# A change to a kernel

A Trainium2 kernel in raw Bass. Each change is traced through the code before it is run; then its result is given, and at the end why.

## The inputs

From the reference program:

~~~python
kernel_name = 'mk_adaln_d1_jaxref_r8_6dfbe1'
~~~

The reference program's inputs, by name, type and shape:

~~~text
L0_attn_x: float32 [4, 512, 128]
L0_attn_Wqkv: float32 [384, 128]
L0_attn_bqkv: float32 [384]
L0_attn_gq: float32 [128]
L0_attn_gk: float32 [128]
L0_attn_Wout: float32 [128, 128]
L0_attn_bout: float32 [128]
L0_attn_gout: float32 [128]
L0_ffn_w_router: float32 [8, 128]
L0_ffn_w_gate: float32 [8, 256, 128]
L0_ffn_w_up: float32 [8, 256, 128]
L0_ffn_w_down: float32 [8, 128, 256]
L0_ffn_ln_gamma: float32 [128]
L0_ffn_ln_beta: float32 [128]
L0_c: float32 [4, 128]
L0_wmod: float32 [128, 768]
~~~

## The kernel

This version passes the check below. Parts that the changes do not touch are left out, as marked.

~~~python
import concourse.bass as bass
from concourse import mybir
from contextlib import ExitStack
P = 128
B, L, D = 4, 512, 128
NT = L // P
TOKENS = B * L
TT = TOKENS // P
H, DH = 16, 8
NE, FF, TOPK = 8, 256, 2
FB = FF // P
RMS_EPS = 1.1920929e-07
LIN_EPS = 1e-06
LN_EPS = 1e-05
THETA = 10000.0
REGION = TOKENS + P
DEAD_ROW = NE * REGION
TILES = TOPK * TT + NE - 1
STAGES = 4
RING = 12
Y_RING = 8
GROUP = 4
TAB = -(-TILES // GROUP) * GROUP
REC = D + 2
W_ALL = 2 * FF + FB * D
W_RING = 3
W_POOL = 5
SKIP = 1 << 20
LOW = 32
SEL = LOW + B
C_ID = 0
C_BLK = C_ID + P
C_HEAD = C_BLK + D
C_UP = C_HEAD + H
C_EXP = C_UP + P
C_BASE = C_EXP + NE
C_COS = C_BASE + NE
C_SIN = C_COS + NT * DH
C_ALL = C_SIN + NT * DH
R_SEL = 0
R_TILE = R_SEL + B * P
R_ALL = R_TILE + TAB * NE
V_BQKV, V_BOUT, V_GQ, V_GK, V_GOUT, V_GAMMA, V_BETA, V_ALL = 0, 384, 512, 640, 768, 896, 1024, 1152
W_QKV, W_OUT, W_ROUTER, W_ATT = 0, 3 * D, 4 * D, 4 * D + NE
def adaln_block(nc, x, watt, wexp, wmod, cond, vecs, consts, rows, dests, out):
# ... lines 46 to 50 left out
    ALU = mybir.AluOpType
    ACT = mybir.ActivationFunctionType
    AX = mybir.AxisListType
    sorted_rows = nc.dram_tensor("sorted_rows", [DEAD_ROW + P, REC], F32).ap()
    expert_rows = nc.dram_tensor("expert_rows", [TOPK * TOKENS, D], F32).ap()
# ... lines 56 to 59 left out
    with ctx:
        def sb(name, shape, dt=F32):
            return ctx.enter_context(nc.sbuf_tensor(name, shape, dt))
        def sem(name):
            return ctx.enter_context(nc.semaphore(name))
        x_sb = sb("x_sb", [P, TT, D])
        cst = sb("cst", [P, C_ALL])
        row_sb = sb("row_sb", [SEL, R_ALL])
# ... lines 68 to 70 left out
        bias_in = sb("bias_in", [LOW + 1, 4 * D])
        bias_parts = sb("bias_parts", [LOW + 1, 4 * D], F32R)
        ones_r = sb("ones_r", [LOW + 1, P], F32R)
        watt_sb = sb("watt_sb", [P, W_ATT])
        wq_hi = sb("wq_hi", [P, 3 * D], F32R)
        wq_lo = sb("wq_lo", [P, 3 * D], F32R)
        wmod_sb = sb("wmod_sb", [P, 6 * D])
        cond_sb = sb("cond_sb", [P, B])
        scond = sb("scond", [P, SEL])
        ones16 = sb("ones16", [P, P], BF16)
        up16 = sb("up16", [P, P], BF16)
        neg_half = sb("neg_half", [P, NT])
        half_pair = sb("half_pair", [P, NT, 2])
        rope_c = sb("rope_c", [P, NT, 2 * D])
        rope_s = sb("rope_s", [P, NT, 2 * D])
        mcol = sb("mcol", [P, 2, 2, B])
        mod4 = sb("mod4", [SEL, 4, D])
# ... lines 88 to 91 left out
        sel_r = sb("sel_r", [SEL, B, P], F32R)
# ... lines 93 to 157 left out
        before = sb("before", [1, TAB])
# ... lines 159 to 161 left out
        w_in = sb("w_in", [P, W_RING, W_ALL])
        w_high = sb("w_high", [P, NE, W_ALL], F32R)
# ... lines 164 to 180 left out
        ta_ps, tb_ps, v_ps, n_ps, m_ps, w_ps = [ctx.enter_context(nc.psum_tensor(f"bank{i}", [P, 512], F32)) for i in range(6)]
        qk_ps = ctx.enter_context(nc.psum_tensor("qk_ps", [P, NT, 2, D], F32))
        VK, DEN = 0, 160
        LG, RK, CNT = 0, 64, 128
        xT_bank, g_bank, hT_bank, y_bank = (ta_ps, tb_ps), (v_ps, n_ps), (m_ps, w_ps), (qk_ps[:, 0:2], qk_ps[:, 2:4])
        s = {n: sem(n) for n in (
            "ld_x0 ld_x1 ld_x2 ld_x3 ld_cst ld_gqk ld_vec ld_bias ld_cond ld_mod ld_att ld_rows ld_dest "
            "bias_zero bias_hi bias_ok onesr_ok wq_hi_ok wq_ok scond0 scond_ok sel_r_ok ones_ok up_ok exp_ok rope_ok vone_ok "
            "modcol_ps mcol_ok mod4_ps mod4_ok row_step row_parts_ok modbc_ps modbc_ok beta_ps beta_ok "
            "moments1 ve1_ok rs1_ok nm1_ok z_ok zT_ps hf_ok hT_hi_ok hT_ok qkv_ps v_ok qk_ok ssq_ok msq_ok rqk_ok "
            "ra_ok rot_ok kf_ok qT_ps qfT_ok vk_ps kv_ok res_ps den_ok rden_ok attn_ok aT_ps attnT_ok o_ps o_ok "
            "oss_ok oms_ok ors_ok og_ok x2_ok moments2 ve2_ok rs2_ok nm2_ok z2_ok h2T_ps h2T_ok h2c_ok h2_ok dup_ok "
            "lg_ps choose_step gap_ok tanh_ok sel_ok selsum_ok carry_ok carry16_ok rank_ps "
            "pos_ok posk_ok slot_ok pad_ok pad_dest_ok scat0 scat1 "
            "cnt_ps cnt_ok nt_ok table_step tab_ok pads_out w_hi w_lo w_hi2 w_lo2 "
            "xT_ps xT_hi xT_ok gu_ps gact_ok hid_ok hidT_ps hidT_hi hidT_ok y_ps yrow_ok "
            "xb_ok ysum_ok moments3 ve3_ok rs3_ok nm3_ok z3_ok fin_ok res_ok").split()}
        ld_w = [sem(f"ld_w{q}") for q in range(W_RING)]
        ld_tile = [sem(f"ld_tile{q}") for q in range(RING)]
        y_out = [sem(f"y_out{q}") for q in range(Y_RING)]
        ld_y = [sem(f"ld_y{b}") for b in range(B)]
        stored = sem("stored")
        block = ctx.enter_context(nc.Block())
        ident = cst[:, C_ID:C_ID + P]
        def pipeline(count, stages):
            for n in range(count + max(k for k, _ in stages)):
                for k, stage in stages:
                    if 0 <= n - k < count:
                        stage(n - k)
        def followed(stage, then, item=0):
            def both(b):
                stage(b)
                if b == item:
                    then()
            return both
        def table_values(engine, entries, max_val):
            _, values = nc.values_load_multi_w_load_instructions(
                entries, engines=[engine], min_val=0, max_val=max_val,
                skip_runtime_bounds_check_because="the entries are within this range by the arithmetic that makes them")
            return values
        @block.sync
        def _(sp):
            sp.dma_start(x_sb[:, 0:NT, :], x_v[:, 0:NT, :]).then_inc(s["ld_x0"], 16)
            sp.dma_start(cst[:], consts).then_inc(s["ld_cst"], 16)
            sp.dma_start(gqk[:], vecs[:, V_GQ:V_GQ + 2 * D].to_broadcast([P, 2 * D])).then_inc(s["ld_gqk"], 16)
            sp.dma_start(watt_sb[:], watt).then_inc(s["ld_att"], 16)
            for b in range(1, B):
                sp.dma_start(x_sb[:, b * NT:(b + 1) * NT, :], x_v[:, b * NT:(b + 1) * NT, :]).then_inc(s[f"ld_x{b}"], 16)
            sp.dma_start(dest_sb[:], dests).then_inc(s["ld_dest"], 16)
            for e in range(NE):
                if e >= W_RING:
                    sp.wait_ge(s["w_lo"], e - W_RING + 1)
                sp.dma_start(w_in[:, e % W_RING], wexp[:, e]).then_inc(ld_w[e % W_RING], 16)
            sp.wait_ge(s["pad_dest_ok"], 1)
            sp.dma_start(sorted_rows[DEAD_ROW:DEAD_ROW + P, :], pad[:]).then_inc(s["pads_out"], 16)
            sp.wait_ge(s["cnt_ok"], 1)
            for e in range(NE):
                if e % GROUP == 0:
                    counts = table_values(mybir.EngineType.SP, cnt_i[0:1, e:e + GROUP], TOKENS)
                sp.dma_start(sorted_rows[bass.ds(counts[e % GROUP] + e * REGION, P), :], pad[:]).then_inc(s["pads_out"], 16)
            sp.wait_ge(s["tab_ok"], 1)
            sp.wait_ge(s["pads_out"], 16 * (NE + 1))
            sp.wait_ge(s["scat0"], 16 * NT * TOPK * 2)
            sp.wait_ge(s["scat1"], 16 * NT * TOPK * 2)
            for j in range(TILES):
                q = j % RING
                if j % GROUP == 0:
                    first_rows = table_values(mybir.EngineType.SP, tile_tab[0:1, 1, j:j + GROUP], DEAD_ROW)
                if j >= RING:
                    last = j - RING
                    sp.wait_ge(s["xT_ps"], last + 1)
                    sp.wait_ge(s["hid_ok"], last + 1)
                    sp.wait_ge(y_out[last % Y_RING], 16 * (last // Y_RING + 1))
                sp.dma_start(xt[:, q, :], sorted_rows[bass.ds(first_rows[j % GROUP], P), :]).then_inc(ld_tile[q], 16)
            for q in range(Y_RING):
                sp.wait_ge(y_out[q], 16 * len(range(q, TILES, Y_RING)))
            for b in range(B):
                for k in range(TOPK):
                    sp.dma_start(yk[b][:, k], rows_v[:, k, b * NT:(b + 1) * NT, :]).then_inc(ld_y[b], 16)
            for b in range(B):
                sp.wait_ge(s["res_ok"], b + 1)
                sp.dma_start(out_v[:, b * NT:(b + 1) * NT, :], res[b]).then_inc(stored, 16)
            sp.wait_ge(stored, 16 * B)
        @block.scalar
        def _(act):
            act.dma_start(cond_sb[:], cond).then_inc(s["ld_cond"], 16)
            act.dma_start(wmod_sb[:], wmod).then_inc(s["ld_mod"], 16)
            act.wait_ge(s["bias_zero"], 1)
            for first in (0, LOW):
                act.dma_start(bias_in[first:first + 1, :], vecs[:, V_BQKV:V_BQKV + 4 * D]).then_inc(s["ld_bias"], 16)
            act.dma_start(vec_sb[:], vecs[:, V_GOUT:V_ALL].to_broadcast([SEL, 3 * D])).then_inc(s["ld_vec"], 16)
            act.dma_start(row_sb[:], rows).then_inc(s["ld_rows"], 16)
            act.wait_ge(s["ld_cond"], 16)
            act.wait_ge(s["scond0"], 1)
            nc.scalar.activation(scond[:, 0:B], cond_sb[:], ACT.Silu)
            nc.scalar.activation(scond[:, LOW:LOW + B], cond_sb[:], ACT.Silu).then_inc(s["scond_ok"], 1)
            act.wait_ge(s["ld_att"], 16)
            nc.scalar.copy(wq_hi[:], watt_sb[:, W_QKV:W_QKV + 3 * D]).then_inc(s["wq_hi_ok"], 1)
            act.wait_ge(s["mod4_ps"], 1)
            nc.scalar.copy(mod4[:].rearrange("b r d -> b (r d)"), n_ps[0:SEL, :]).then_inc(s["mod4_ok"], 1)
            def norm(b):
                act.wait_ge(s["nm1_ok"], b + 1)
                if b >= 2:
                    act.wait_ge(s["zT_ps"], b - 1)
                for i in range(NT):
                    last = nc.scalar.activation(z[:, b % 2, i], x_sb[:, b * NT + i, :], ACT.Identity,
                                                bias=nm1[:, b, i:i + 1], scale=rs1[:, b, i:i + 1])
                last.then_inc(s["z_ok"], 1)
            def modulate(b):
                act.wait_ge(s["zT_ps"], b + 1)
                act.wait_ge(s["mcol_ok"], 2)
                if b >= 1:
                    act.wait_ge(s["hT_ok"], b)
# ... lines 294 to 296 left out
                if b >= 2:
                    act.wait_ge(s["qkv_ps"], 2 * (b - 1))
                nc.scalar.copy(hT_hi[:, b % 2], h_f[:]).then_inc(s["hT_hi_ok"], 1)
            def qk_back(half):
                def stage(b):
                    act.wait_ge(s["qkv_ps"], 2 * b + half + 1)
                    if b >= 2:
                        act.wait_ge(s["ra_ok"], 2 * (b - 2) + half + 1)
                        act.wait_ge(s["ssq_ok"], 2 * (b - 2) + half + 1)
                    t = slice(2 * half, 2 * half + 2)
                    nc.scalar.copy(qk_sb[:, b % 2, t], qk_ps[:, t]).then_inc(s["qk_ok"], 1)
                return stage
            def squares(half):
                def stage(b):
                    act.wait_ge(s["qk_ok"], 2 * b + half + 1)
                    if b >= 1:
                        act.wait_ge(s["ssq_ok"], 2 * b)
                    for i in (2 * half, 2 * half + 1):
                        for j in range(2):
                            last = nc.scalar.activation(sq_junk[:, 2 * i + j], qk_sb[:, b % 2, i, j, :], ACT.Square,
                                                        accum_out=ssq[:, b, i, j:j + 1])
                    last.then_inc(s["ssq_ok"], 1)
                return stage
            def v_back(b):
                act.wait_ge(s["qkv_ps"], 2 * b + 2)
                act.wait_ge(s["vone_ok"], 1)
                if b >= 2:
                    act.wait_ge(s["vk_ps"], b - 1)
                nc.scalar.copy(v_sb[:, b % 2, :, 0:D], v_ps[:].rearrange("p (t d) -> p t d", d=D)).then_inc(s["v_ok"], 1)
            def keys(b):
# ... lines 327 to 332 left out
                last.then_inc(s["kf_ok"], 1)
            def queries(b):
                act.wait_ge(s["qT_ps"], b + 1)
                if b >= 2:
                    act.wait_ge(s["res_ps"], b - 1)
                nc.scalar.activation(qfT[:, b % 2], ta_ps[:], ACT.Relu).then_inc(s["qfT_ok"], 1)
            def attn_back(b):
                act.wait_ge(s["aT_ps"], b + 1)
                if b >= 2:
                    act.wait_ge(s["o_ps"], b - 1)
                nc.scalar.copy(attnT[:, b % 2], tb_ps[:]).then_inc(s["attnT_ok"], 1)
            def out_back(b):
                act.wait_ge(s["o_ps"], b + 1)
                if b >= 2:
                    act.wait_ge(s["og_ok"], b - 1)
                nc.scalar.copy(o_sb[:, b % 2].rearrange("p t d -> p (t d)"), n_ps[:]).then_inc(s["o_ok"], 1)
            def out_squares(b):
                act.wait_ge(s["o_ok"], b + 1)
                if b >= 1:
                    act.wait_ge(s["oss_ok"], b)
                for i in range(NT):
                    last = nc.scalar.activation(o_junk[:, i], o_sb[:, b % 2, i], ACT.Square, accum_out=oss[:, b, i:i + 1])
                last.then_inc(s["oss_ok"], 1)
            def norm2(b):
                act.wait_ge(s["nm2_ok"], b + 1)
                if b >= 2:
# ... lines 359 to 363 left out
                last.then_inc(s["z2_ok"], 1)
            def modulate2(b):
                act.wait_ge(s["h2T_ps"], b + 1)
                if b >= 2:
                    act.wait_ge(s["lg_ps"], b - 1)
                nc.scalar.activation(h2T[:, b % 2], tb_ps[:], ACT.Identity, bias=mcol[:, 1, 0, b:b + 1],
                                     scale=mcol[:, 1, 1, b:b + 1]).then_inc(s["h2T_ok"], 1)
            def repeat_row(b):
                act.wait_ge(s["h2_ok"], b + 1)
                nc.scalar.copy(rec[:, b % 2, :, 1, 0:D], rec[:, b % 2, :, 0, 0:D]).then_inc(s["dup_ok"], 1)
            def router_tanh(b):
                act.wait_ge(s["gap_ok"], 2 * b + 2)
                nc.scalar.activation(tanh_gap[:], gap[:], ACT.Tanh, scale=0.5).then_inc(s["tanh_ok"], 1)
            def modulation_rows():
                for b, ps in enumerate((w_ps, n_ps, tb_ps, m_ps)):
                    act.wait_ge(s["modbc_ps"], b + 1)
                    nc.scalar.copy(mod_bc[:, b], ps[:].rearrange("p (r d) -> p r d", d=D)).then_inc(s["modbc_ok"], 1)
            pipeline(B, [(4, attn_back), (2, norm), (3, v_back), (5, repeat_row), (3, keys), (4, out_back), (4, out_squares),
                         (3, queries), (5, router_tanh), (2, followed(modulate, modulation_rows)), (2, qk_back(0)),
                         (2, squares(0)), (4, norm2), (2, qk_back(1)), (4, modulate2), (2, squares(1))])
            for e in range(W_POOL, NE):
                act.wait_ge(ld_w[e % W_RING], 16 * (e // W_RING + 1))
                nc.scalar.copy(w_high[:, e], w_in[:, e % W_RING]).then_inc(s["w_hi2"], 1)
            act.wait_ge(s["beta_ps"], 1)
            nc.scalar.copy(beta_bc[:].rearrange("p b d -> p (b d)"), tb_ps[:]).then_inc(s["beta_ok"], 1)
            def x_high(j):
                act.wait_ge(s["xT_ps"], j + 1)
                if j >= 2:
                    act.wait_ge(s["gu_ps"], j - 1)
                nc.scalar.copy(xT[:, j % 2, 0, :], xT_bank[j % 2][:, 0:P]).then_inc(s["xT_hi"], 1)
            def gate(j):
                act.wait_ge(s["gu_ps"], j + 1)
                if j >= 2:
                    act.wait_ge(s["hid_ok"], j - 1)
                nc.scalar.activation(gact[:, j % 2, :], g_bank[j % 2][:, 0:FF], ACT.Silu).then_inc(s["gact_ok"], 1)
            def hid_high(j):
                act.wait_ge(s["hidT_ps"], j + 1)
                if j >= 2:
                    act.wait_ge(s["y_ps"], j - 1)
                nc.scalar.copy(hidT[:, j % 2, 0, :], hT_bank[j % 2][:, 0:FF]).then_inc(s["hidT_hi"], 1)
            def y_back(j):
                act.wait_ge(s["y_ps"], j + 1)
                if j >= Y_RING:
                    act.wait_ge(y_out[j % Y_RING], 16 * (j // Y_RING))
                nc.scalar.copy(yrow[:, j % Y_RING, :], y_bank[j % 2][:, 0, 0]).then_inc(s["yrow_ok"], 1)
            pipeline(TILES, [(STAGES, y_back), (0, x_high), (1, gate), (2, hid_high)])
            for b in range(B):
# ... lines 411 to 419 left out
        def _(pool):
            g = nc.gpsimd
            g.memset(bias_in[:], 0.0).then_inc(s["bias_zero"], 1)
            g.memset(scond[:], 0.0).then_inc(s["scond0"], 1)
            g.memset(neg_half[:], -0.5).then_inc(s["exp_ok"], 1)
            g.memset(half_pair[:, :, 0:1], 0.5).then_inc(s["exp_ok"], 1)
            g.memset(half_pair[:, :, 1:2], -0.5).then_inc(s["exp_ok"], 1)
            g.memset(v_sb[:, :, :, D:D + 1], 1.0).then_inc(s["vone_ok"], 1)
            g.memset(pad[:], 0.0).then_inc(s["pad_ok"], 1)
            pool.wait_ge(s["pad_ok"], 1)
            g.memset(pad[:, D + 1:D + 2].bitcast(I32), SKIP).then_inc(s["pad_dest_ok"], 1)
            pool.wait_ge(s["exp_ok"], 3)
            def scale_and_shift(b, ve, rs, nm, ve_ok, rs_ok, nm_ok):
                pool.wait_ge(ve_ok, b + 1)
                g.tensor_tensor(rs[:, b], ve[:, b], neg_half[:], ALU.pow).then_inc(rs_ok, 1)
                pool.wait_ge(rs_ok, b + 1)
                g.tensor_tensor(nm[:, b], nm[:, b], rs[:, b], ALU.mult).then_inc(nm_ok, 1)
            def norm_scale(b):
                scale_and_shift(b, ve1, rs1, nm1, s["ve1_ok"], s["rs1_ok"], s["nm1_ok"])
            def norm2_scale(b):
                scale_and_shift(b, ve2, rs2, nm2, s["ve2_ok"], s["rs2_ok"], s["nm2_ok"])
            def qk_scale(b):
                pool.wait_ge(s["ssq_ok"], 2 * b + 2)
                g.tensor_scalar(msq[:, b], ssq[:, b], 1.0 / D, RMS_EPS, ALU.mult, ALU.add).then_inc(s["msq_ok"], 1)
                pool.wait_ge(s["msq_ok"], b + 1)
                g.tensor_tensor(rqk[:, b], msq[:, b], half_pair[:], ALU.pow).then_inc(s["rqk_ok"], 1)
            def out_scale(b):
                pool.wait_ge(s["oss_ok"], b + 1)
                g.tensor_scalar(oms[:, b], oss[:, b], 1.0 / D, RMS_EPS, ALU.mult, ALU.add).then_inc(s["oms_ok"], 1)
                pool.wait_ge(s["oms_ok"], b + 1)
                g.tensor_tensor(ors[:, b], oms[:, b], neg_half[:], ALU.pow).then_inc(s["ors_ok"], 1)
            def scatter(i, k):
                def stage(b):
                    pool.wait_ge(s["slot_ok"], b + 1)
                    pool.wait_ge(s["dup_ok"], b + 1)
                    g.indirect_dma_start(
                        out=sorted_rows, out_offset=bass.IndirectOffsetOnAxis(ap=slot[:, b % 2, i, k:k + 1], axis=0),
                        in_=rec[:, b % 2, i, k, :], in_offset=None).then_inc(s[f"scat{b % 2}"], 16)
                return stage
            pool.wait_ge(s["ld_gqk"], 16)
            pool.wait_ge(s["ld_cst"], 16)
            heads = lambda ap: ap.rearrange("p (m e) -> p m e", e=DH)
            gains = heads(gqk[:])
            pairs = lambda ap: ap.rearrange("p m (c two) -> p m c two", two=2)
            for i in range(NT):
                cos = cst[:, C_COS + i * DH:C_COS + (i + 1) * DH].unsqueeze(1).to_broadcast([P, 2 * H, DH])
                g.tensor_tensor(heads(rope_c[:, i]), gains, cos, ALU.mult).then_inc(s["rope_ok"], 1)
            norm_scale(0)
            for i in range(NT):
                sin = pairs(cst[:, C_SIN + i * DH:C_SIN + (i + 1) * DH].unsqueeze(1).to_broadcast([P, 2 * H, DH]))
                for c in range(2):
                    g.tensor_tensor(pairs(heads(rope_s[:, i]))[:, :, :, c], pairs(gains)[:, :, :, 1 - c], sin[:, :, :, c],
                                    ALU.mult).then_inc(s["rope_ok"], 1)
            def split_weights(e):
                pool.wait_ge(ld_w[e % W_RING], 16 * (e // W_RING + 1))
                g.tensor_copy(w_high[:, e], w_in[:, e % W_RING]).then_inc(s["w_hi"], 1)
                pool.wait_ge(s["w_hi"], e + 1)
                g.tensor_tensor(w_low[:, e], w_in[:, e % W_RING], w_high[:, e].bitcast(F32), ALU.subtract).then_inc(s["w_lo"], 1)
            def norm_scale_later(b):
                if b > 0:
                    norm_scale(b)
            def scatters(tiles):
                return [(5 if n >= 2 else 4, scatter(n // TOPK, n % TOPK)) for n in tiles]
            def split(first, count):
                return lambda: [split_weights(e) for e in range(first, first + count)]
            pipeline(B, scatters(range(2, 7)) + [(2, followed(qk_scale, split(2, 2)))] + scatters([7])
                     + [(3, followed(out_scale, split(4, 1))), (0, followed(norm_scale_later, split(0, 2), 1))]
                     + scatters([0, 1]) + [(3, norm2_scale)])
            for j in range(TILES):
                q = j % RING
                pool.wait_ge(s["yrow_ok"], j + 1)
                g.indirect_dma_start(
                    out=expert_rows, out_offset=bass.IndirectOffsetOnAxis(ap=xt[:, q, D + 1:D + 2].bitcast(U32), axis=0),
# ... lines 493 to 497 left out
        def _(dve):
# ... lines 499 to 510 left out
            def all_stats(b):
                dve.wait_ge(s[f"ld_x{b}"], 16)
                layer_stats(b, lambda i: x_sb[:, b * NT + i, :], st1, mv1, nm1, ve1, s["moments1"], s["ve1_ok"])
            def first_stats():
                all_stats(0)
            def stats(b):
                if b > 0:
                    all_stats(b)
            def stats2(b):
                dve.wait_ge(s["x2_ok"], b + 1)
                layer_stats(b, lambda i: x_sb[:, b * NT + i, :], st2, mv2, nm2, ve2, s["moments2"], s["ve2_ok"])
            def low_part(b):
                dve.wait_ge(s["hT_hi_ok"], b + 1)
                if b >= 2:
                    dve.wait_ge(s["qkv_ps"], 2 * (b - 1))
                v.tensor_tensor(hT_lo[:, b % 2], h_f[:], hT_hi[:, b % 2].bitcast(F32), ALU.subtract).then_inc(s["hT_ok"], 1)
            def rotate(half):
                def stage(b):
                    t = slice(2 * half, 2 * half + 2)
                    n = 2 * b + half + 1
                    flat = lambda ap: ap.rearrange("p t q d -> p (t q d)")
                    pairs = lambda ap: ap.rearrange("p (m two) -> p m two", two=2)
                    r_a, r_b, qk = flat(ra[:, b % 2, t]), flat(rb[:, t]), flat(qk_sb[:, b % 2, t])
                    rc, rs = (rope[:, t].rearrange("p t d -> p (t d)") for rope in (rope_c, rope_s))
                    dve.wait_ge(s["qk_ok"], n)
                    dve.wait_ge(s["rope_ok"], 3 * NT)
                    if b >= 2:
                        dve.wait_ge(s["kf_ok"], b - 1)
                        dve.wait_ge(s["qT_ps"], b - 1)
                    v.tensor_tensor(r_a, qk, rc, ALU.mult)
                    v.tensor_tensor(pairs(r_b)[:, :, 0], pairs(qk)[:, :, 1], pairs(rs)[:, :, 0], ALU.mult)
                    v.tensor_tensor(pairs(r_b)[:, :, 1], pairs(qk)[:, :, 0], pairs(rs)[:, :, 1], ALU.mult).then_inc(s["ra_ok"], 1)
                    dve.wait_ge(s["ra_ok"], n)
                    v.tensor_tensor(r_a, r_a, r_b, ALU.add).then_inc(s["rot_ok"], 1)
                return stage
            def summary(b):
                dve.wait_ge(s["vk_ps"], b + 1)
                if b >= 2:
                    dve.wait_ge(s["res_ps"], b - 1)
                v.tensor_tensor(kv[:, b % 2, 0:D], m_ps[:, VK:VK + D], cst[:, C_BLK:C_BLK + D], ALU.mult)
                v.tensor_scalar(kv[:, b % 2, D:D + H], cst[:, C_HEAD:C_HEAD + H], m_ps[:, VK + D:VK + D + 1], None,
                                ALU.mult).then_inc(s["kv_ok"], 1)
# ... lines 553 to 567 left out
            def gate_out(b):
                dve.wait_ge(s["o_ok"], b + 1)
                dve.wait_ge(s["modbc_ok"], B)
                v.tensor_tensor(og[:], o_sb[:, b % 2],
                                mod_bc[:, b, 0:1].to_broadcast([P, NT, D]), ALU.mult).then_inc(s["og_ok"], 1)
# ... lines 573 to 588 left out
            def choose(b):
# ... lines 590 to 601 left out
                v.tensor_tensor(gap[:, :, 0], top[:, :, 0], top[:, :, 1], ALU.subtract).then_inc(s["gap_ok"], 1)
                v.tensor_tensor(gap[:, :, 1], top[:, :, 1], top[:, :, 0], ALU.subtract).then_inc(s["gap_ok"], 1)
                dve.wait_ge(s["choose_step"], 5 * b + 3)
                v.tensor_copy(topf[:], topi[:, :, 0:TOPK]).then_inc(s["choose_step"], 1)
# ... lines 606 to 614 left out
                v.tensor_tensor(sel16[:], onehot[:, :, 0], onehot[:, :, 1], ALU.add).then_inc(s["sel_ok"], 1)
            def place(b):
                dve.wait_ge(s["rank_ps"], b + 1)
                v.tensor_tensor(pos[:], w_ps[:, RK:RK + NT * NE].rearrange("p (t e) -> p t e", e=NE),
# ... lines 619 to 639 left out
            dve.wait_ge(s["ones_ok"], 1)
            v.tensor_copy(ones_r[:], ones16[0:LOW + 1]).then_inc(s["onesr_ok"], 1)
            v.memset(carry[:], 0.0).then_inc(s["carry_ok"], 1)
            v.memset(carry16[:], 0.0).then_inc(s["carry16_ok"], 1)
            v.memset(nt_one[:], 1.0).then_inc(s["ones_ok"], 1)
            first_stats()
            dve.wait_ge(s["modcol_ps"], 1)
            cols = m_ps[:, 0:4 * B].rearrange("p (n c b) -> p n c b", n=2, c=2)
            v.tensor_copy(mcol[:, :, 0], cols[:, :, 0]).then_inc(s["mcol_ok"], 1)
            v.tensor_scalar_add(mcol[:, :, 1], cols[:, :, 1], 1.0).then_inc(s["mcol_ok"], 1)
            dve.wait_ge(s["wq_hi_ok"], 1)
            v.tensor_tensor(wq_lo[:], watt_sb[:, W_QKV:W_QKV + 3 * D], wq_hi[:].bitcast(F32), ALU.subtract).then_inc(s["wq_ok"], 1)
            dve.wait_ge(s["ld_bias"], 32)
            v.tensor_copy(bias_parts[:], bias_in[:]).then_inc(s["bias_hi"], 1)
            dve.wait_ge(s["bias_hi"], 1)
            v.tensor_tensor(bias_parts[LOW:LOW + 1], bias_in[LOW:LOW + 1], bias_parts[LOW:LOW + 1].bitcast(F32),
                            ALU.subtract).then_inc(s["bias_ok"], 1)
            dve.wait_ge(s["ld_rows"], 16)
            v.tensor_copy(sel_r[:].rearrange("r b p -> r (b p)"), row_sb[:, R_SEL:R_SEL + B * P]).then_inc(s["sel_r_ok"], 1)
            def modulation_rows():
                dve.wait_ge(s["mod4_ok"], 1)
                gates = mod4[:, 0:4:3]
                v.tensor_scalar(mod_sgn[:], gates, 0.0, 0.5, ALU.is_ge, ALU.subtract).then_inc(s["row_step"], 1)
                v.scalar_tensor_tensor(out=mod_mag[:], in0=gates, scalar=-1.0, in1=gates, op0=ALU.mult,
                                       op1=ALU.max).then_inc(s["row_step"], 1)
                v.tensor_scalar_add(mod_row[:, 1], mod4[:, 2], 1.0)
                v.tensor_copy(mod_row[:, 2], mod4[:, 1])
                dve.wait_ge(s["row_step"], 2)
                v.tensor_scalar(mod_mag[:], mod_mag[:], 0.25, 2.0, ALU.max, ALU.mult).then_inc(s["row_step"], 1)
                dve.wait_ge(s["row_step"], 3)
                v.tensor_tensor(mod_mag[:], mod_sgn[:], mod_mag[:], ALU.mult).then_inc(s["row_step"], 1)
                dve.wait_ge(s["row_step"], 4)
                dve.wait_ge(s["ld_vec"], 16)
                v.tensor_tensor(mod_row[:, 0], mod_mag[:, 0], vec_sb[:, 0:D], ALU.mult)
                v.tensor_tensor(mod_row[:, 3:5], mod_mag[:, 1:2].to_broadcast([SEL, 2, D]),
                                vec_sb[:, D:3 * D].rearrange("b (r d) -> b r d", d=D), ALU.mult).then_inc(s["row_step"], 1)
                dve.wait_ge(s["row_step"], 5)
                v.tensor_copy(row_parts[:], mod_row[:]).then_inc(s["row_step"], 1)
                dve.wait_ge(s["row_step"], 6)
                v.tensor_tensor(row_parts[LOW:SEL], mod_row[LOW:SEL], row_parts[LOW:SEL].bitcast(F32),
                                ALU.subtract).then_inc(s["row_parts_ok"], 1)
                v.tensor_copy(up16[:], cst[:, C_UP:C_UP + P]).then_inc(s["up_ok"], 1)
            modulation_rows()
            pipeline(B, [(5, place), (3, summary), (4, residual), (2, low_part), (4, stats2), (0, stats), (3, divide),
                         (2, rotate(0)), (2, rotate(1)), (4, record_rows), (4, choose), (3, gate_out)])
            dve.wait_ge(s["cnt_ps"], 1)
            v.tensor_copy(cnt_i[:], w_ps[0:1, CNT:CNT + NE]).then_inc(s["cnt_ok"], 1)
            v.tensor_scalar_add(cnt_p[:], w_ps[0:1, CNT:CNT + NE], float(P - 1)).then_inc(s["nt_ok"], 1)
            dve.wait_ge(s["nt_ok"], 1)
            v.tensor_single_scalar(nt_i[:], cnt_p[:], 7, ALU.arith_shift_right).then_inc(s["nt_ok"], 1)
            dve.wait_ge(s["nt_ok"], 2)
            v.tensor_copy(nt_f[:], nt_i[:]).then_inc(s["nt_ok"], 1)
            dve.wait_ge(s["nt_ok"], 3)
            v.tensor_tensor_scan(nt_cum[:], nt_one[:], nt_f[:], 0.0, ALU.mult, ALU.add).then_inc(s["nt_ok"], 1)
            dve.wait_ge(s["nt_ok"], 4)
            tiles = row_sb[0:1, R_TILE:R_TILE + TAB * NE].rearrange("p (j e) -> p j e", e=NE)
            v.tensor_tensor(past[:], tiles, nt_cum[:].unsqueeze(1).to_broadcast([1, TAB, NE]), ALU.is_ge).then_inc(s["table_step"], 1)
            dve.wait_ge(s["table_step"], 1)
            v.tensor_tensor(pastn[:], past[:], nt_f[:].unsqueeze(1).to_broadcast([1, TAB, NE]), ALU.mult).then_inc(s["table_step"], 1)
            v.tensor_reduce(ex_f[:], past[:], AX.X, ALU.add).then_inc(s["table_step"], 1)
            dve.wait_ge(s["table_step"], 2)
            v.tensor_reduce(before[:], pastn[:], AX.X, ALU.add).then_inc(s["table_step"], 1)
            dve.wait_ge(s["table_step"], 3)
            v.tensor_scalar(tile_tab[:, 0], ex_f[:], float(NE - 1), None, ALU.min)
            v.tensor_scalar(row_f[:], ex_f[:], float(REGION), None, ALU.mult).then_inc(s["table_step"], 1)
            dve.wait_ge(s["table_step"], 4)
            v.tensor_tensor(ahead[:], tiles[:, :, 0], before[:], ALU.subtract).then_inc(s["table_step"], 1)
            dve.wait_ge(s["table_step"], 6)
            dve.wait_ge(s["table_step"], 5)
            v.scalar_tensor_tensor(out=row_f[:], in0=ahead[:], scalar=float(P), in1=row_f[:], op0=ALU.mult,
                                   op1=ALU.add).then_inc(s["table_step"], 1)
            dve.wait_ge(s["table_step"], 7)
            v.tensor_scalar(tile_tab[:, 1], row_f[:], float(DEAD_ROW), None, ALU.min).then_inc(s["tab_ok"], 1)
            for n, e in enumerate(range(W_POOL, NE)):
                dve.wait_ge(s["w_hi2"], n + 1)
                v.tensor_tensor(w_low[:, e], w_in[:, e % W_RING], w_high[:, e].bitcast(F32), ALU.subtract).then_inc(s["w_lo2"], 1)
            dve.wait_ge(s["beta_ok"], 1)
            for b in range(B):
                rows_b = x_sb[:, b * NT:(b + 1) * NT, :]
                last = v.tensor_tensor(rows_b, rows_b, beta_bc[:, b:b + 1].to_broadcast([P, NT, D]), ALU.add)
            last.then_inc(s["xb_ok"], 1)
            def x_low(j):
                dve.wait_ge(s["xT_hi"], j + 1)
                v.tensor_tensor(xT[:, j % 2, 1, :], xT_bank[j % 2][:, 0:P], xT[:, j % 2, 0, :].bitcast(F32),
                                ALU.subtract).then_inc(s["xT_ok"], 1)
            def hidden(j):
                dve.wait_ge(s["gact_ok"], j + 1)
                if j >= 2:
                    dve.wait_ge(s["hidT_ps"], j - 1)
                v.scalar_tensor_tensor(out=hid[:, j % 2, :], in0=gact[:, j % 2, :], scalar=xt[:, j % RING, D:D + 1],
                                       in1=g_bank[j % 2][:, FF:2 * FF], op0=ALU.mult, op1=ALU.mult).then_inc(s["hid_ok"], 1)
            def hid_low(j):
                dve.wait_ge(s["hidT_hi"], j + 1)
                v.tensor_tensor(hidT[:, j % 2, 1, :], hT_bank[j % 2][:, 0:FF], hidT[:, j % 2, 0, :].bitcast(F32),
                                ALU.subtract).then_inc(s["hidT_ok"], 1)
            pipeline(TILES, [(0, x_low), (1, hidden), (2, hid_low)])
            def sum_stats(b):
                dve.wait_ge(ld_y[b], 32)
                if b >= 2:
                    dve.wait_ge(s["z3_ok"], b - 1)
                v.tensor_tensor(ysum[:, b % 2], yk[b][:, 0], yk[b][:, 1], ALU.add).then_inc(s["ysum_ok"], 1)
                dve.wait_ge(s["ysum_ok"], b + 1)
                layer_stats(b, lambda i: ysum[:, b % 2, i], st3, mv3, nm3, ve3, s["moments3"], s["ve3_ok"])
# ... lines 743 to 751 left out
        def _(pe):
# ... lines 753 to 758 left out
            last.then_inc(s["modcol_ps"], 1)
            mm(n_ps[0:SEL, :], scond[:], wmod_sb[:, 2 * D:6 * D], start=True, stop=True).then_inc(s["mod4_ps"], 1)
            def turn_z(b):
                pe.wait_ge(s["ld_cst"], 16)
                pe.wait_ge(s["z_ok"], b + 1)
# ... lines 764 to 766 left out
                    last = turn(ta_ps[:, i * P:(i + 1) * P], z[:, b % 2, i], ident)
                last.then_inc(s["zT_ps"], 1)
            def modulation_rows():
                pe.wait_ge(s["row_parts_ok"], 1)
                pe.wait_ge(s["sel_r_ok"], 1)
                rows4 = row_parts[:, 0:4].rearrange("b r d -> b (r d)")
                pe.wait_ge(s["mcol_ok"], 2)
                pe.wait_ge(s["mod4_ok"], 1)
                for b, ps in enumerate((w_ps, n_ps, tb_ps, m_ps)):
                    mm(ps[:], sel_r[:, b], rows4, start=True, stop=True).then_inc(s["modbc_ps"], 1)
            def project(half):
                def stage(b):
                    pe.wait_ge(s["hT_ok"], b + 1)
                    pe.wait_ge(s["wq_ok"], 1)
                    pe.wait_ge(s["bias_ok"], 1)
                    pe.wait_ge(s["onesr_ok"], 1)
                    if b >= 1:
                        pe.wait_ge(s["qk_ok"], 2 * (b - 1) + half + 1)
                        pe.wait_ge(s["v_ok"], b)
                    for i in (2 * half, 2 * half + 1):
                        hi, lo = (part[:, b % 2, i * P:(i + 1) * P] for part in (hT_hi, hT_lo))
                        for dst, c in ((qk_ps[:, i].rearrange("p q d -> p (q d)"), slice(0, 2 * D)),
                                       (v_ps[:, i * D:(i + 1) * D], slice(2 * D, 3 * D))):
                            mm(dst, ones_r[:], bias_parts[:, c], start=True, stop=False)
                            mm(dst, hi, wq_hi[:, c], start=False, stop=False)
                            mm(dst, hi, wq_lo[:, c], start=False, stop=False)
                            last = mm(dst, lo, wq_hi[:, c], start=False, stop=True)
                    last.then_inc(s["qkv_ps"], 1)
                return stage
            def turn_q(b):
                pe.wait_ge(s["rot_ok"], 2 * b + 2)
                pe.wait_ge(s["hf_ok"], b + 1)
                for i in range(NT):
                    last = turn(ta_ps[:, i * P:(i + 1) * P], ra[:, b % 2, i, 0], ident)
                last.then_inc(s["qT_ps"], 1)
            def keys_values(b):
                pe.wait_ge(s["kf_ok"], b + 1)
                pe.wait_ge(s["v_ok"], b + 1)
                if b == 0:
                    pe.wait_ge(s["modbc_ok"], B)
                else:
                    pe.wait_ge(s["den_ok"], b)
                for i in range(NT):
                    last = mm(m_ps[:, VK:VK + D + 1], kf[:, b % 2, i], v_sb[:, b % 2, i], start=(i == 0), stop=(i == NT - 1))
                last.then_inc(s["vk_ps"], 1)
            def attend(b):
                pe.wait_ge(s["kv_ok"], b + 1)
                pe.wait_ge(s["qfT_ok"], b + 1)
                if b >= 1:
                    pe.wait_ge(s["o_ok"], b)
                for i in range(NT):
                    qi = qfT[:, b % 2, i * P:(i + 1) * P]
                    mm(n_ps[:, i * D:(i + 1) * D], qi, kv[:, b % 2, 0:D], start=True, stop=True)
                    last = mm(m_ps[:, DEN + i * H:DEN + (i + 1) * H], qi, kv[:, b % 2, D:D + H], start=True, stop=True)
                last.then_inc(s["res_ps"], 1)
            def turn_attn(b):
                pe.wait_ge(s["attn_ok"], b + 1)
                if b == 0:
                    pe.wait_ge(s["modbc_ok"], 3)
                else:
                    pe.wait_ge(s["h2T_ok"], b)
# ... lines 828 to 830 left out
            def project_out(b):
                pe.wait_ge(s["attnT_ok"], b + 1)
                for i in range(NT):
                    oi = n_ps[:, i * D:(i + 1) * D]
                    mm(oi, ones_r[:], bias_parts[:, 3 * D:4 * D], start=True, stop=False)
                    last = mm(oi, attnT[:, b % 2, i * P:(i + 1) * P], watt_sb[:, W_OUT:W_OUT + D], start=False, stop=True)
                last.then_inc(s["o_ps"], 1)
            def turn_z2(b):
                pe.wait_ge(s["z2_ok"], b + 1)
                pe.wait_ge(s["attnT_ok"], b + 1)
                for i in range(NT):
                    last = turn(tb_ps[:, i * P:(i + 1) * P], z2[:, b % 2, i], ident)
                last.then_inc(s["h2T_ps"], 1)
            def route(b):
                pe.wait_ge(s["h2T_ok"], b + 1)
                if b >= 1:
                    pe.wait_ge(s["pos_ok"], b)
                for i in range(NT):
                    last = mm(w_ps[:, LG + i * NE:LG + (i + 1) * NE], h2T[:, b % 2, i * P:(i + 1) * P],
                              watt_sb[:, W_ROUTER:W_ROUTER + NE], start=True, stop=True)
                last.then_inc(s["lg_ps"], 1)
            def rank(b):
# ... lines 853 to 855 left out
                pe.wait_ge(s["carry16_ok"], b + 1)
                rk = w_ps[:, RK:RK + NT * NE].rearrange("p (t e) -> p t e", e=NE)
                mm(rk, up16[:], sel16[:], start=True, stop=False)
                for d in range(1, NT):
                    mm(rk[:, d:], ones16[:], sel16[:, 0:NT - d], start=False, stop=False)
                mm(rk, ones16[:], carry16[:].unsqueeze(1).to_broadcast([P, NT, NE]), start=False, stop=True).then_inc(s["rank_ps"], 1)
            pipeline(B, [(2, followed(turn_z, modulation_rows)), (3, attend), (2, project(0)), (2, project(1)), (4, turn_z2),
                         (3, turn_attn), (4, route), (3, project_out), (2, turn_q), (4, rank), (2, keys_values)])
            pe.wait_ge(s["h2T_ok"], B)
            pe.wait_ge(s["attnT_ok"], B)
            for b in range(B):
                last = mm(tb_ps[:, b * P:(b + 1) * P], sel_r[:, b], row_parts[:, 4], start=True, stop=True)
            last.then_inc(s["beta_ps"], 1)
            pe.wait_ge(s["carry16_ok"], B + 1)
            mm(w_ps[:, CNT:CNT + NE], ones16[:], carry16[:], start=True, stop=True).then_inc(s["cnt_ps"], 1)
            pe.wait_ge(s["tab_ok"], 1)
            pe.wait_ge(s["beta_ok"], 1)
            pe.wait_ge(s["w_lo"], W_POOL)
            pe.wait_ge(s["w_lo2"], NE - W_POOL)
            def x_turn(j):
                pe.wait_ge(ld_tile[j % RING], 16 * (j // RING) + 16)
                if j >= 2:
                    pe.wait_ge(s["xT_ok"], j - 1)
                turn(xT_bank[j % 2][:, 0:P], xt[:, j % RING, 0:D], ident).then_inc(s["xT_ps"], 1)
# ... lines 880 to 935 left out
def kernel(**inputs):
# ... lines 937 to 957 left out
    aps = {k: nc.dram_tensor(k, v.shape, mybir.dt.from_np(v.dtype), kind="ExternalInput").ap() for k, v in arrays.items()}
    out = nc.dram_tensor("out", (TOKENS, D), mybir.dt.float32, kind="ExternalOutput").ap()
# ... lines 960 to 963 left out
~~~

## The check

Each version is built for the chip and then run in the instruction-level simulator with its race detector on. The run must end, and the outputs must be finite and agree with the reference within bounds. A version can fail by a data race, a semaphore race, a deadlock, NaN or inf, wrong values, a read of memory that it has not written, or a refusal by the build. The simulator fills memory that was never written with NaN and refuses most reads of bytes that still belong to an earlier tile.

## Change 1, to the kernel above

~~~diff
--- before.py
+++ after.py
@@ -76,6 +76,7 @@
         wq_lo = sb("wq_lo", [P, 3 * D], F32R)
         wmod_sb = sb("wmod_sb", [P, 6 * D])
         cond_sb = sb("cond_sb", [P, B])
+        warm = sb("warm", [1, 1])
         scond = sb("scond", [P, SEL])
         ones16 = sb("ones16", [P, P], BF16)
         up16 = sb("up16", [P, P], BF16)
@@ -192,7 +193,7 @@
             "oss_ok oms_ok ors_ok og_ok x2_ok moments2 ve2_ok rs2_ok nm2_ok z2_ok h2T_ps h2T_ok h2c_ok h2_ok dup_ok "
             "lg_ps choose_step gap_ok tanh_ok sel_ok selsum_ok carry_ok carry16_ok rank_ps "
             "pos_ok posk_ok slot_ok pad_ok pad_dest_ok scat0 scat1 "
-            "cnt_ps cnt_ok nt_ok table_step tab_ok pads_out w_hi w_lo w_hi2 w_lo2 "
+            "cnt_ps cnt_ok nt_ok table_step tab_ok pads_out w_hi w_lo w_lo2 "
             "xT_ps xT_hi xT_ok gu_ps gact_ok hid_ok hidT_ps hidT_hi hidT_ok y_ps yrow_ok "
             "xb_ok ysum_ok moments3 ve3_ok rs3_ok nm3_ok z3_ok fin_ok res_ok").split()}
         ld_w = [sem(f"ld_w{q}") for q in range(W_RING)]
@@ -265,19 +266,20 @@
         def _(act):
             act.dma_start(cond_sb[:], cond).then_inc(s["ld_cond"], 16)
             act.dma_start(wmod_sb[:], wmod).then_inc(s["ld_mod"], 16)
+            act.wait_ge(s["scond0"], 1)
+            nc.scalar.activation(warm[:], scond[0:1, 0:1], ACT.Silu)
             act.wait_ge(s["bias_zero"], 1)
             for first in (0, LOW):
                 act.dma_start(bias_in[first:first + 1, :], vecs[:, V_BQKV:V_BQKV + 4 * D]).then_inc(s["ld_bias"], 16)
             act.dma_start(vec_sb[:], vecs[:, V_GOUT:V_ALL].to_broadcast([SEL, 3 * D])).then_inc(s["ld_vec"], 16)
             act.dma_start(row_sb[:], rows).then_inc(s["ld_rows"], 16)
             act.wait_ge(s["ld_cond"], 16)
-            act.wait_ge(s["scond0"], 1)
             nc.scalar.activation(scond[:, 0:B], cond_sb[:], ACT.Silu)
             nc.scalar.activation(scond[:, LOW:LOW + B], cond_sb[:], ACT.Silu).then_inc(s["scond_ok"], 1)
             act.wait_ge(s["ld_att"], 16)
             nc.scalar.copy(wq_hi[:], watt_sb[:, W_QKV:W_QKV + 3 * D]).then_inc(s["wq_hi_ok"], 1)
-            act.wait_ge(s["mod4_ps"], 1)
-            nc.scalar.copy(mod4[:].rearrange("b r d -> b (r d)"), n_ps[0:SEL, :]).then_inc(s["mod4_ok"], 1)
+            act.wait_ge(s["ld_bias"], 32)
+            nc.scalar.copy(bias_parts[:], bias_in[:]).then_inc(s["bias_hi"], 1)
             def norm(b):
                 act.wait_ge(s["nm1_ok"], b + 1)
                 if b >= 2:
@@ -374,16 +376,25 @@
             def router_tanh(b):
                 act.wait_ge(s["gap_ok"], 2 * b + 2)
                 nc.scalar.activation(tanh_gap[:], gap[:], ACT.Tanh, scale=0.5).then_inc(s["tanh_ok"], 1)
+            def modulation_copy():
+                act.wait_ge(s["mod4_ps"], 1)
+                nc.scalar.copy(mod4[:].rearrange("b r d -> b (r d)"), n_ps[0:SEL, :]).then_inc(s["mod4_ok"], 1)
             def modulation_rows():
-                for b, ps in enumerate((w_ps, n_ps, tb_ps, m_ps)):
+                for b, ps in enumerate((w_ps, n_ps, tb_ps, w_ps)):
                     act.wait_ge(s["modbc_ps"], b + 1)
                     nc.scalar.copy(mod_bc[:, b], ps[:].rearrange("p (r d) -> p r d", d=D)).then_inc(s["modbc_ok"], 1)
+            def high_parts(first, end):
+                for e in range(first, end):
+                    act.wait_ge(ld_w[e % W_RING], 16 * (e // W_RING + 1))
+                    nc.scalar.copy(w_high[:, e], w_in[:, e % W_RING]).then_inc(s["w_hi"], 1)
+            between = {0: modulation_rows, 1: lambda: high_parts(0, 2), 2: lambda: high_parts(2, 4), 3: lambda: high_parts(4, W_POOL)}
+            def rest_of_squares(b):
+                squares(1)(b)
+                between[b]()
             pipeline(B, [(4, attn_back), (2, norm), (3, v_back), (5, repeat_row), (3, keys), (4, out_back), (4, out_squares),
-                         (3, queries), (5, router_tanh), (2, followed(modulate, modulation_rows)), (2, qk_back(0)),
-                         (2, squares(0)), (4, norm2), (2, qk_back(1)), (4, modulate2), (2, squares(1))])
-            for e in range(W_POOL, NE):
-                act.wait_ge(ld_w[e % W_RING], 16 * (e // W_RING + 1))
-                nc.scalar.copy(w_high[:, e], w_in[:, e % W_RING]).then_inc(s["w_hi2"], 1)
+                         (3, queries), (5, router_tanh), (2, followed(modulate, modulation_copy)), (2, qk_back(0)),
+                         (2, squares(0)), (4, norm2), (2, qk_back(1)), (4, modulate2), (2, rest_of_squares)])
+            high_parts(W_POOL, NE)
             act.wait_ge(s["beta_ps"], 1)
             nc.scalar.copy(beta_bc[:].rearrange("p b d -> p (b d)"), tb_ps[:]).then_inc(s["beta_ok"], 1)
             def x_high(j):
@@ -456,6 +467,7 @@
                         out=sorted_rows, out_offset=bass.IndirectOffsetOnAxis(ap=slot[:, b % 2, i, k:k + 1], axis=0),
                         in_=rec[:, b % 2, i, k, :], in_offset=None).then_inc(s[f"scat{b % 2}"], 16)
                 return stage
+            norm_scale(0)
             pool.wait_ge(s["ld_gqk"], 16)
             pool.wait_ge(s["ld_cst"], 16)
             heads = lambda ap: ap.rearrange("p (m e) -> p m e", e=DH)
@@ -464,15 +476,12 @@
             for i in range(NT):
                 cos = cst[:, C_COS + i * DH:C_COS + (i + 1) * DH].unsqueeze(1).to_broadcast([P, 2 * H, DH])
                 g.tensor_tensor(heads(rope_c[:, i]), gains, cos, ALU.mult).then_inc(s["rope_ok"], 1)
-            norm_scale(0)
             for i in range(NT):
                 sin = pairs(cst[:, C_SIN + i * DH:C_SIN + (i + 1) * DH].unsqueeze(1).to_broadcast([P, 2 * H, DH]))
                 for c in range(2):
                     g.tensor_tensor(pairs(heads(rope_s[:, i]))[:, :, :, c], pairs(gains)[:, :, :, 1 - c], sin[:, :, :, c],
                                     ALU.mult).then_inc(s["rope_ok"], 1)
             def split_weights(e):
-                pool.wait_ge(ld_w[e % W_RING], 16 * (e // W_RING + 1))
-                g.tensor_copy(w_high[:, e], w_in[:, e % W_RING]).then_inc(s["w_hi"], 1)
                 pool.wait_ge(s["w_hi"], e + 1)
                 g.tensor_tensor(w_low[:, e], w_in[:, e % W_RING], w_high[:, e].bitcast(F32), ALU.subtract).then_inc(s["w_lo"], 1)
             def norm_scale_later(b):
@@ -482,8 +491,8 @@
                 return [(5 if n >= 2 else 4, scatter(n // TOPK, n % TOPK)) for n in tiles]
             def split(first, count):
                 return lambda: [split_weights(e) for e in range(first, first + count)]
-            pipeline(B, scatters(range(2, 7)) + [(2, followed(qk_scale, split(2, 2)))] + scatters([7])
-                     + [(3, followed(out_scale, split(4, 1))), (0, followed(norm_scale_later, split(0, 2), 1))]
+            pipeline(B, scatters(range(2, 7)) + [(2, followed(qk_scale, split(0, 2), 2))] + scatters([7])
+                     + [(3, followed(out_scale, split(2, 3), 1)), (0, norm_scale_later)]
                      + scatters([0, 1]) + [(3, norm2_scale)])
             for j in range(TILES):
                 q = j % RING
@@ -643,20 +652,18 @@
             v.memset(carry16[:], 0.0).then_inc(s["carry16_ok"], 1)
             v.memset(nt_one[:], 1.0).then_inc(s["ones_ok"], 1)
             first_stats()
+            dve.wait_ge(s["wq_hi_ok"], 1)
+            v.tensor_tensor(wq_lo[:], watt_sb[:, W_QKV:W_QKV + 3 * D], wq_hi[:].bitcast(F32), ALU.subtract).then_inc(s["wq_ok"], 1)
+            dve.wait_ge(s["bias_hi"], 1)
+            v.tensor_tensor(bias_parts[LOW:LOW + 1], bias_in[LOW:LOW + 1], bias_parts[LOW:LOW + 1].bitcast(F32),
+                            ALU.subtract).then_inc(s["bias_ok"], 1)
             dve.wait_ge(s["modcol_ps"], 1)
             cols = m_ps[:, 0:4 * B].rearrange("p (n c b) -> p n c b", n=2, c=2)
             v.tensor_copy(mcol[:, :, 0], cols[:, :, 0]).then_inc(s["mcol_ok"], 1)
             v.tensor_scalar_add(mcol[:, :, 1], cols[:, :, 1], 1.0).then_inc(s["mcol_ok"], 1)
-            dve.wait_ge(s["wq_hi_ok"], 1)
-            v.tensor_tensor(wq_lo[:], watt_sb[:, W_QKV:W_QKV + 3 * D], wq_hi[:].bitcast(F32), ALU.subtract).then_inc(s["wq_ok"], 1)
-            dve.wait_ge(s["ld_bias"], 32)
-            v.tensor_copy(bias_parts[:], bias_in[:]).then_inc(s["bias_hi"], 1)
-            dve.wait_ge(s["bias_hi"], 1)
-            v.tensor_tensor(bias_parts[LOW:LOW + 1], bias_in[LOW:LOW + 1], bias_parts[LOW:LOW + 1].bitcast(F32),
-                            ALU.subtract).then_inc(s["bias_ok"], 1)
-            dve.wait_ge(s["ld_rows"], 16)
-            v.tensor_copy(sel_r[:].rearrange("r b p -> r (b p)"), row_sb[:, R_SEL:R_SEL + B * P]).then_inc(s["sel_r_ok"], 1)
             def modulation_rows():
+                dve.wait_ge(s["ld_rows"], 16)
+                v.tensor_copy(sel_r[:].rearrange("r b p -> r (b p)"), row_sb[:, R_SEL:R_SEL + B * P]).then_inc(s["sel_r_ok"], 1)
                 dve.wait_ge(s["mod4_ok"], 1)
                 gates = mod4[:, 0:4:3]
                 v.tensor_scalar(mod_sgn[:], gates, 0.0, 0.5, ALU.is_ge, ALU.subtract).then_inc(s["row_step"], 1)
@@ -679,8 +686,7 @@
                 v.tensor_tensor(row_parts[LOW:SEL], mod_row[LOW:SEL], row_parts[LOW:SEL].bitcast(F32),
                                 ALU.subtract).then_inc(s["row_parts_ok"], 1)
                 v.tensor_copy(up16[:], cst[:, C_UP:C_UP + P]).then_inc(s["up_ok"], 1)
-            modulation_rows()
-            pipeline(B, [(5, place), (3, summary), (4, residual), (2, low_part), (4, stats2), (0, stats), (3, divide),
+            pipeline(B, [(5, place), (3, summary), (4, residual), (2, followed(low_part, modulation_rows)), (4, stats2), (0, stats), (3, divide),
                          (2, rotate(0)), (2, rotate(1)), (4, record_rows), (4, choose), (3, gate_out)])
             dve.wait_ge(s["cnt_ps"], 1)
             v.tensor_copy(cnt_i[:], w_ps[0:1, CNT:CNT + NE]).then_inc(s["cnt_ok"], 1)
@@ -710,8 +716,8 @@
                                    op1=ALU.add).then_inc(s["table_step"], 1)
             dve.wait_ge(s["table_step"], 7)
             v.tensor_scalar(tile_tab[:, 1], row_f[:], float(DEAD_ROW), None, ALU.min).then_inc(s["tab_ok"], 1)
-            for n, e in enumerate(range(W_POOL, NE)):
-                dve.wait_ge(s["w_hi2"], n + 1)
+            for e in range(W_POOL, NE):
+                dve.wait_ge(s["w_hi"], e + 1)
                 v.tensor_tensor(w_low[:, e], w_in[:, e % W_RING], w_high[:, e].bitcast(F32), ALU.subtract).then_inc(s["w_lo2"], 1)
             dve.wait_ge(s["beta_ok"], 1)
             for b in range(B):
@@ -770,9 +776,9 @@
                 pe.wait_ge(s["row_parts_ok"], 1)
                 pe.wait_ge(s["sel_r_ok"], 1)
                 rows4 = row_parts[:, 0:4].rearrange("b r d -> b (r d)")
-                pe.wait_ge(s["mcol_ok"], 2)
-                pe.wait_ge(s["mod4_ok"], 1)
-                for b, ps in enumerate((w_ps, n_ps, tb_ps, m_ps)):
+                for b, ps in enumerate((w_ps, n_ps, tb_ps, w_ps)):
+                    if ps is w_ps and b > 0:
+                        pe.wait_ge(s["modbc_ok"], 1)
                     mm(ps[:], sel_r[:, b], rows4, start=True, stop=True).then_inc(s["modbc_ps"], 1)
             def project(half):
                 def stage(b):
@@ -802,9 +808,8 @@
             def keys_values(b):
                 pe.wait_ge(s["kf_ok"], b + 1)
                 pe.wait_ge(s["v_ok"], b + 1)
-                if b == 0:
-                    pe.wait_ge(s["modbc_ok"], B)
-                else:
+                pe.wait_ge(s["mcol_ok"], 2)
+                if b >= 1:
                     pe.wait_ge(s["den_ok"], b)
                 for i in range(NT):
                     last = mm(m_ps[:, VK:VK + D + 1], kf[:, b % 2, i], v_sb[:, b % 2, i], start=(i == 0), stop=(i == NT - 1))
@@ -812,7 +817,9 @@
             def attend(b):
                 pe.wait_ge(s["kv_ok"], b + 1)
                 pe.wait_ge(s["qfT_ok"], b + 1)
-                if b >= 1:
+                if b == 0:
+                    pe.wait_ge(s["modbc_ok"], 2)
+                else:
                     pe.wait_ge(s["o_ok"], b)
                 for i in range(NT):
                     qi = qfT[:, b % 2, i * P:(i + 1) * P]
@@ -843,7 +850,9 @@
                 last.then_inc(s["h2T_ps"], 1)
             def route(b):
                 pe.wait_ge(s["h2T_ok"], b + 1)
-                if b >= 1:
+                if b == 0:
+                    pe.wait_ge(s["modbc_ok"], B)
+                else:
                     pe.wait_ge(s["pos_ok"], b)
                 for i in range(NT):
                     last = mm(w_ps[:, LG + i * NE:LG + (i + 1) * NE], h2T[:, b % 2, i * P:(i + 1) * P],
@@ -859,7 +868,7 @@
                 for d in range(1, NT):
                     mm(rk[:, d:], ones16[:], sel16[:, 0:NT - d], start=False, stop=False)
                 mm(rk, ones16[:], carry16[:].unsqueeze(1).to_broadcast([P, NT, NE]), start=False, stop=True).then_inc(s["rank_ps"], 1)
-            pipeline(B, [(2, followed(turn_z, modulation_rows)), (3, attend), (2, project(0)), (2, project(1)), (4, turn_z2),
+            pipeline(B, [(2, turn_z), (3, attend), (2, project(0)), (2, followed(project(1), modulation_rows)), (4, turn_z2),
                          (3, turn_attn), (4, route), (3, project_out), (2, turn_q), (4, rank), (2, keys_values)])
             pe.wait_ge(s["h2T_ok"], B)
             pe.wait_ge(s["attnT_ok"], B)
~~~

### Trace

1. The hunks, in order.
   - New `warm` [1,1] in SBUF; `w_hi2` is dropped.
   - ACT: a Silu into `warm`, with the `scond0` wait moved up; `bias_parts` is copied here (`bias_hi`); the `mod4` copy moves to `modulation_copy`.
   - ACT: the mod_bc banks become w, n, tb, w; `high_parts` makes every `w_high[:, e]` and increments `w_hi`, placed by `between` after `squares(1)` for e = 0 to 4 and after the pipeline for the rest.
   - Pool: `norm_scale(0)` goes earlier; `split_weights` only waits on `w_hi` and subtracts; the placement is `split(0, 2)` after qk_scale(2) and `split(2, 3)` after out_scale(1).
   - DVE: wq_lo and the low bias come first, `modulation_rows` follows low_part(0), and the tail waits on `w_hi`.
   - PE: `modulation_rows` follows project(1)(0); the waits on `mcol_ok` and `modbc_ok` in keys_values, attend and route change.

2. `warm`. `nc.scalar.activation(warm[:], scond[0:1, 0:1], ACT.Silu)` reads bytes that Pool's memset wrote. `act.wait_ge(s["scond0"], 1)` stands directly before it. The later Silu calls rewrite scond on the same queue, which the Trainium skill describes as strict FIFO for ScalarE. `warm` has no reader, and its operands are SBUF. Settled by the wait.

3. `bias_parts`. ACT waited on `bias_zero` and then waits on `ld_bias` 32 (two DMAs of 16) before its copy. DVE waits `bias_hi` 1 before rewriting row LOW, and PE project waits `bias_ok`. The path memset, DMA, copy, subtract, matmul is ordered. In DVE's prefix the wq_hi and bias_hi producers precede ACT's pipeline and need only DMAs and the memsets, so no cycle starts there.

4. PSUM for the modulation rows. Does w_ps, used twice, race? For the fourth matmul PE meets `if ps is w_ps and b > 0` and waits `modbc_ok` 1, so ACT's first copy out of w_ps is complete. At b = 0 nothing printed has used w_ps before. n_ps held the mod4 product; `row_parts_ok` follows DVE's `mod4_ok` wait, so that copy is done. m_ps still holds the columns until keys_values(0), which now waits `mcol_ok` 2. attend(0) overwrites n_ps after `modbc_ok` 2; turn_attn(0) waits 3 for tb_ps; route(0) waits B = 4 for w_ps. Each bank has its line.

5. Trip n = 2 of the pipelines. ACT: norm(0), modulate(0), modulation_copy, qk_back(0)(0), squares(0)(0), qk_back(1)(0), squares(1)(0), then `between[0]` = modulation_rows. DVE: low_part(0), then modulation_rows, which needs `mod4_ok`. PE: turn_z(0), project(0)(0), project(1)(0), then modulation_rows, which needs `row_parts_ok`. The mod4 copy on ACT waits only for a PE matmul issued before PE's pipeline. None of the entries listed here waits on a later trip of another engine.

6. Weight ring, first trips. W_RING is 3, so SP loads e = 0, 1, 2 freely and e = 3 needs `w_lo` 1.
   - ACT's `between` runs at b = 1, n = 3: `high_parts(0, 2)`, bringing `w_hi` to 2.
   - At b = 2, n = 4: `high_parts(2, 4)`; e = 2 is loaded, while e = 3 waits `ld_w[0]` 32 and hence `w_lo` 1.
   - Pool supplies this from `split(0, 2)` after qk_scale(2), in its trip n = 4. qk_scale(2) waits `ssq_ok` 6, which ACT's squares(1)(2) gives before its high_parts call.
   - Pool's trip n = 3 before it needs `oss_ok` 1 (out_squares(0), early in ACT's n = 4) and `ve2_ok` 1, both upstream of that point.
   
   So `w_lo` reaches 2, e = 3 loads, and `w_hi` becomes 4.

7. Weight ring, the next trip. Pool's entry is `(3, followed(out_scale, split(2, 3), 1))`, stage 3 with b = 1, so it too runs in Pool's trip n = 4. `split(2, 3)` covers range(2, 5): e = 2, 3, 4, waiting `w_hi` 3, 4 and 5. The first two are met after step 6. Who gives the fifth increment? Only `3: lambda: high_parts(4, W_POOL)`, run by rest_of_squares(3): stage 2 with b = 3 is ACT's trip n = 5, and that is the last entry of ACT's stage list.

8. What must ACT pass first in trip n = 5? The list holds `(4, norm2)` before `(2, rest_of_squares)`. At n = 5 norm2 has b = 1, and its printed first line is `act.wait_ge(s["nm2_ok"], b + 1)`, that is `nm2_ok` 2. The remaining lines of norm2 are left out, but this wait is printed.

9. Who gives the second `nm2_ok`? scale_and_shift ends with `.then_inc(nm_ok, 1)`, and norm2_scale passes `s["nm2_ok"]`; no other printed line increments it, and the calls to layer_stats hand over only `moments2` and `ve2_ok`. norm2_scale is `(3, norm2_scale)`, the last entry of Pool's list, so norm2_scale(1) falls in trip n = 4, after the out_scale(1) entry and its split. Trip n = 3 gave only `nm2_ok` 1.

10. The circle is closed. Pool at n = 4, in split_weights(4), waits `w_hi` 5. ACT at n = 5 reaches the copy for e = 4 only after norm2(1), which waits `nm2_ok` 2. Pool issues that increment only after split_weights(4). Could Pool run ahead through the wait? `pool.wait_ge` stands in Pool's own stream before norm2_scale(1), so it cannot. Could out_scale(1) belong to a later trip? `stage(n - k)` with k = 3 and b = 1 gives n = 4, and `followed` calls its second part inside the same stage call. Before the change Pool copied w_high itself and split one expert after out_scale(0), needing no later ACT work; the new dependence creates the cycle.

11. Remaining places. DVE's tail waits `w_hi` 6 to 8, given by `high_parts(W_POOL, NE)` after ACT's pipeline; the count 2 + 2 + 1 + 3 = 8 is right, though never reached. `w_hi` has one incrementing engine, so no mixed increments meet a wait. `norm_scale(0)` still follows `exp_ok` 3, and its neg_half is written. w_in slots are reused only after `w_lo`, which follows the ACT read through `w_hi`.

12. Forecast: buffers and banks appear ordered and no unwritten read shows in the printed lines. The wait cycle between Pool's `w_hi` 5 and ACT's `nm2_ok` 2 lies on every schedule, so the run should stop with Pool and ACT blocked, and PE, DVE and SP stranded behind them.

Verdict before the run: it deadlocks (chance of passing: 3 in 100).

### Result

The version failed with a data race.

~~~text
RaceCondition: Single-core race (core 0)
WRITE(scond) without proper synchronization with prior op READ(scond) which is Activation instruction #3, but this WRITE is only synchronized with Activation instructions through #0.
Prior Instruction I-548 : ACT Activation wait:S[scond0]>=1 out=[dt.float32@warm_set:[[1, 1], [1, 1]]] in=[dt.float32@scond_set:[[36, 1], [1, 1]], 0, 1, 0] func=ActivationFunctionType.Silu 
Current Instruction I-555 : ACT Activation wait:S[ld_cond]>=16 out=[dt.float32@scond_set:[[36, 128], [1, 4]]] in=[dt.float32@cond_sb_set:[[4, 128], [1, 4]], 0, 1, 0] func=ActivationFunctionType.Silu 
~~~

## Trying a fix

The message pairs I-548, the new Silu into `warm` waiting `scond0` 1, with I-555, the first cond Silu waiting `ld_cond` 16. I-548 is Activation instruction #3 and reads `scond[0:1, 0:1]`; I-555 writes `scond[:, 0:B]`, which contains it, while synchronized with ACT only through #0. Step 2 relied on queue order, but the check wants a completion wait. The added `warm` line set this off, since it reads `scond` and no wait covers that read. A repair must order its read before the rewrite; a semaphore does so without moving it. The run stopped before the second fault, the cycle of steps 7 to 10: Pool's trip 4 waits `w_hi` 5 before `norm2_scale(1)`, and ACT's trip 5 needs `nm2_ok` 2 before making it. Moving expert 4's split to `out_scale(2)` in Pool's trip 5 breaks it and keeps the copies on ACT.

~~~diff
--- before.py
+++ after.py
@@ -194,5 +194,5 @@
             "lg_ps choose_step gap_ok tanh_ok sel_ok selsum_ok carry_ok carry16_ok rank_ps "
             "pos_ok posk_ok slot_ok pad_ok pad_dest_ok scat0 scat1 "
-            "cnt_ps cnt_ok nt_ok table_step tab_ok pads_out w_hi w_lo w_lo2 "
+            "cnt_ps cnt_ok nt_ok table_step tab_ok pads_out w_hi w_lo w_lo2 warm_ok "
             "xT_ps xT_hi xT_ok gu_ps gact_ok hid_ok hidT_ps hidT_hi hidT_ok y_ps yrow_ok "
             "xb_ok ysum_ok moments3 ve3_ok rs3_ok nm3_ok z3_ok fin_ok res_ok").split()}
@@ -268,5 +268,5 @@
             act.dma_start(wmod_sb[:], wmod).then_inc(s["ld_mod"], 16)
             act.wait_ge(s["scond0"], 1)
-            nc.scalar.activation(warm[:], scond[0:1, 0:1], ACT.Silu)
+            nc.scalar.activation(warm[:], scond[0:1, 0:1], ACT.Silu).then_inc(s["warm_ok"], 1)
             act.wait_ge(s["bias_zero"], 1)
             for first in (0, LOW):
@@ -275,4 +275,5 @@
             act.dma_start(row_sb[:], rows).then_inc(s["ld_rows"], 16)
             act.wait_ge(s["ld_cond"], 16)
+            act.wait_ge(s["warm_ok"], 1)
             nc.scalar.activation(scond[:, 0:B], cond_sb[:], ACT.Silu)
             nc.scalar.activation(scond[:, LOW:LOW + B], cond_sb[:], ACT.Silu).then_inc(s["scond_ok"], 1)
@@ -493,5 +494,5 @@
                 return lambda: [split_weights(e) for e in range(first, first + count)]
             pipeline(B, scatters(range(2, 7)) + [(2, followed(qk_scale, split(0, 2), 2))] + scatters([7])
-                     + [(3, followed(out_scale, split(2, 3), 1)), (0, norm_scale_later)]
+                     + [(3, followed(followed(out_scale, split(2, 2), 1), split(4, 1), 2)), (0, norm_scale_later)]
                      + scatters([0, 1]) + [(3, norm2_scale)])
             for j in range(TILES):
~~~

`warm_ok` completes the read before either scond rewrite, and its producer stands earlier on ACT. Pool's trip 4 then needs only `w_hi` 4, given at the end of ACT's trip 4. `out_scale(2)` waits `oss_ok` 3 from ACT's trip 6, after `w_hi` 5, so the later split adds no cycle. `w_lo` still reaches 5. The semaphore replaces `w_hi2`. The remaining risk is an ordering fault in the left-out lines or among the moved modulation rows. Chance of passing: 85 in 100.

The patched version passed the check.

The passing run confirms that both edits together satisfy the check; it was not run on a chip. `warm_ok` removes the reported race by ordering the read before the rewrite; this half of the patch changes no result by the code. The moved split removes the cycle by the code, but no run tested it alone. "Must order its read" is too strong: a read of bytes never rewritten would also do. "Needs only `w_hi` 4" is right about `w_hi` alone: Pool's trip 4 also waits on other semaphores, among them `ssq_ok` 6, `oss_ok` 2 from ACT's trip 5, `slot_ok` 1 and `dup_ok` 1. The line that increments `slot_ok` is left out, so for that wait the argument rests on the passing run.

## Why change 1 failed

The rule, as the message applies it here: on ScalarE a write after a read of the same bytes needs a wait or an explicit drain that covers the read's completion. Before the change no printed ACT instruction read scond before the Silu that fills it, so `scond0` was enough.

The cycle's rule is that a wait may not stand before the increment its own producer needs. Formerly Pool made `w_high` for its own splits.

On a chip a late read would change only `warm`, which has no printed reader.

On a chip. Only the checker objects to this; by the code and the pages no harm to the result on a chip follows (not run).

The trace in hindsight. Step 2 went wrong: it let strict FIFO plus `scond0` close the hazard, but `scond0` orders only Pool's memset before the read. The printed code showed the convention: `squares` waits on ACT's own `ssq_ok` before reusing `sq_junk`, and `out_squares` on `oss_ok`. Step 12's "buffers and banks appear ordered" falls with it, and so does its forecast, with the verdict, that this run would end in the deadlock.

Steps 7 to 10 recount correctly, but the race stopped the simulator before the hang could show. In the patched version `split(2, 2)` follows out_scale(1), and `split(4, 1)` follows out_scale(2) in Pool's trip n = 5. `out_squares(2)`, in ACT's trip n = 6, already comes after the fifth `w_hi`, so that split waits for nothing later than out_scale(2) does.

To carry over. When an added instruction reads a buffer that the same engine later rewrites, look for a wait that covers the read's completion; this race detector does not accept queue order on ScalarE as that wait.
